# A change to a kernel

A Trainium2 kernel in raw Bass. Each change is traced through the code before it is run; then its result is given, and at the end why.

## The inputs

From the reference program:

~~~python
kernel_name = 'mk_lm_tower_d1_tok_ids256_r4_b7be50'
~~~

The reference program's inputs, by name, type and shape:

~~~text
x: int32 [2, 2048]
L0_tok_ple_table: float32 [32000, 512]
L0_attn_ln_g: float32 [64]
L0_attn_ln_b: float32 [64]
L0_attn_in_w: float32 [256, 64]
L0_attn_conv_w: float32 [128, 4]
L0_attn_conv_b: float32 [128]
L0_attn_out_w: float32 [64, 256]
L0_attn_f_in_w: float32 [256, 128]
L0_attn_f_conv_w: float32 [128, 4]
L0_attn_f_conv_b: float32 [128]
L0_attn_f_xproj_w: float32 [40, 128]
L0_attn_f_dt_w: float32 [128, 8]
L0_attn_f_dt_b: float32 [128]
L0_attn_f_Alog: float32 [128, 16]
L0_attn_f_D: float32 [128]
L0_attn_f_out_w: float32 [128, 128]
L0_attn_b_in_w: float32 [256, 128]
L0_attn_b_conv_w: float32 [128, 4]
L0_attn_b_conv_b: float32 [128]
L0_attn_b_xproj_w: float32 [40, 128]
L0_attn_b_dt_w: float32 [128, 8]
L0_attn_b_dt_b: float32 [128]
L0_attn_b_Alog: float32 [128, 16]
L0_attn_b_D: float32 [128]
L0_attn_b_out_w: float32 [128, 128]
L0_ffn_router_w: float32 [32, 64]
L0_ffn_router_b: float32 [32]
L0_ffn_W1: float32 [32, 64, 16]
L0_ffn_b1: float32 [32, 16]
L0_ffn_W2: float32 [32, 16, 64]
L0_ffn_b2: float32 [32, 64]
~~~

## The kernel

This version passes the check below. Parts that the changes do not touch are left out, as marked.

~~~python
from contextlib import ExitStack
import numpy as np
import concourse.bass as bass
from concourse import mybir
from concourse.alu_op_type import AluOpType as ALU
ACT = mybir.ActivationFunctionType
F32 = mybir.dt.float32
BF16 = mybir.dt.bfloat16
I32 = mybir.dt.int32
AX = mybir.AxisListType.X
P = 128
T = 512
NQ = 4
NR = 4
# ... lines 15 to 18 left out
        self.eng, self.sem, self.k = eng, sem, 0
    def mark(self, ins):
        ins.then_inc(self.sem, 1)
        self.k += 1
    def wait(self):
        self.eng.wait_ge(self.sem, self.k)
# ... lines 25 to 27 left out
def build(nc, ins, out):
    x, table = ins["x"], ins["L0_tok_ple_table"]
    B, L = x.shape
    V, HID = table.shape
    DM = ins["L0_attn_ln_g"].shape[0]
    DH = ins["L0_attn_conv_w"].shape[0]
    NS = ins["L0_attn_f_Alog"].shape[1]
    R = ins["L0_attn_f_dt_w"].shape[1]
    E, _, H = ins["L0_ffn_W1"].shape
    SLICE = 3
    NTOK = B * L
    TILES = NTOK // P
    TB = TILES // B
    TC = T // P
    NCH = NTOK // T
    CB = L // T
    NBLK = E * H // P
    UNITS = 2 * NCH
    PADW = L + 6
    DIRS = ("f", "b")
# ... lines 48 to 50 left out
    def way(u):
        return (u % (2 * CB)) // CB
# ... lines 53 to 75 left out
    dve_nth, pool_nth = {}, {}
# ... lines 77 to 92 left out
    with ExitStack() as ctx:
# ... lines 94 to 96 left out
        def sem(name):
            if name not in sems:
                sems[name] = ctx.enter_context(nc.semaphore(name))
            return sems[name]
        def wait(eng, name, value):
            if value > 0:
                eng.wait_ge(sem(name), value)
        ps = ctx.enter_context(nc.psum_tensor("ps", [P, 8, T], F32))
        bc_dram = nc.dram_tensor("bc_dram", (UNITS, 2 * NS, T), F32, kind="Internal").ap()
        dt_dram = nc.dram_tensor("dt_dram", (UNITS, P, T), F32, kind="Internal").ap()
        du_dram = nc.dram_tensor("du_dram", (UNITS, P, T), F32, kind="Internal").ap()
        ident = sb("ident", [P, P])
# ... lines 109 to 111 left out
        nought = sb("nought", [P, P])
        wT = sb("wT", [P, 16, P])
        Bw = sb("Bw", [P, 2, NR, P])
# ... lines 115 to 118 left out
        skip = sb("skip", [P, 2, P])
        negA = sb("negA", [P, 2, NQ, NR])
        dt_b = sb("dt_b", [P, 2])
# ... lines 122 to 125 left out
        b1 = sb("b1", [P, NBLK])
# ... lines 127 to 141 left out
        dtS = sb("dtS", [P, 2, NQ, T])
        duS = sb("duS", [P, 2, NQ, T])
        repB = sb("repB", [P, 2, 2, T])
        repC = sb("repC", [P, 2, NR, T])
        v_ = sb("v_", [P, T])
        e_ = sb("e_", [P, T])
        l_ = sb("l_", [P, T])
        dt = sb("dt", [P, T])
        du = sb("du", [P, T])
        bc_sb = sb("bc_sb", [2 * NS, T])
        ga = sb("ga", [P, T])
        xc = sb("xc", [P, 2, TC, DM])
        sq = sb("sq", [P, TC, DM])
# ... lines 155 to 175 left out
        conv_w, a = carve(a, 3, 4)
        dir_w, a = carve(a, 2, 2, P)
        taps, a = carve(a, 2, 2, DM)
        dir_taps, a = carve(a, 2, 4, P)
# ... lines 180 to 182 left out
        dskip, a = carve(a, 2)
        dir_ow, a = carve(a, 2, P)
        out_w, a = carve(a, 4 * DM, rows=DM)
        router_w, a = carve(a, DM, rows=E)
        alog, a = carve(a, 2, NQ, NS)
# ... lines 188 to 195 left out
        def conv_wT(d, k):
# ... lines 197 to 202 stand in the diff
        eq_ps = ps[:, ZED, 384:384 + TC * E].rearrange("p (t e) -> p t e", e=E)
# ... lines 204 to 207 left out
        def x_of(u):
            return xr[:, u % 4, :]
# ... lines 210 to 227 left out
            return x0[:, tile:tile + TC, :]
# ... lines 229 to 235 stand in the diff
        for h in range(2):
            first_loads.append((ln_g[DM * h:DM * h + DM], col(A("ln_g"))))
            first_loads.append((ln_b[DM * h:DM * h + DM], col(A("ln_b"))))
        first_loads.append((router_w, F("router_w")))
        for d, n in enumerate(DIRS):
            ld = way_loads[d]
            ld.append((dir_w[:, d], A(n + "_in_w").rearrange("(h c) j -> c h j", h=2)))
            ld.append((conv_w[:, 1 + d, :], A(n + "_conv_w")))
            ld.append((conv_b[:, 1 + d:2 + d], col(A(n + "_conv_b"))))
            ld.append((dt_w[:, d], A(n + "_dt_w")))
# ... lines 246 to 256 stand in the diff
                           F("W1").rearrange("(n e) d h -> d n e h", n=NBLK)))
# ... lines 258 to 264 stand in the diff
        def _(sp):
            sp.dma_start(ids[:], x.rearrange("b (t p) -> (b t) p", p=P)).then_inc(sem("ids_in"), 16)
            with nc.allow_non_contiguous_dma(reason="b1 is 2 KB"):
                for dst, src in first_loads[0::2]:
                    sp.dma_start(dst, src).then_inc(sem("first_in"), 16)
# ... lines 270 to 275 stand in the diff
            def store_dt(u):
                sp.wait_ge(sem("dt_ready"), u + 1)
                sp.dma_start(dt_dram[u], dt[:]).then_inc(sem("dt_in_dram"), 16)
            def store_du(u):
                sp.wait_ge(sem("du_ready"), u + 1)
                sp.dma_start(du_dram[u], du[:]).then_inc(sem("du_in_dram"), 16)
            def spread(dst, rows):
# ... lines 283 to 295 stand in the diff
                if u >= 2:
# ... lines 297 to 303 stand in the diff
                at = NS * of + 4 * r
                return bc_dram[u][at:at + 4].unsqueeze(0).broadcast_to([32, 4, T])
# ... lines 306 to 316 left out
            def store_out(u):
                m = nth(u)
                to = out.rearrange("b (t p) d -> p (b t) d", p=P)[:, tile0(u):tile0(u) + TC, :]
# ... lines 320 to 327 stand in the diff
            store_bc(1)
            load_B(1)
            store_dt(1)
            store_du(1)
# ... lines 332 to 340 stand in the diff
                if u + 2 < UNITS:
# ... lines 342 to 347 left out
                if u + 2 < UNITS:
                    store_dt(u + 2)
# ... lines 350 to 355 stand in the diff
        @block.gpsimd
        def _(pool):
# ... lines 358 to 364 left out
            rows = table.rearrange("v (s d) -> (v s) d", d=DM)
            def gather(t):
                pool.indirect_dma_start(
                    out=x0[:, t, :], out_offset=None, in_=rows,
# ... lines 369 to 379 stand in the diff
                pool.wait_ge(sem(f"duS_in_{u % 2}"), loaded(u))
                pool.wait_ge(sem(f"repB_in_{u % 2}"), B_loaded(u))
                wait(pool, "folded", NR * (u - 1) + r + 1)
                row = repB[:, u % 2, on_pool(u).index(r), :].unsqueeze(1).broadcast_to([P, NQ, T])
                pool.tensor_tensor(st[:, r], duS[:, u % 2], row, ALU.mult).then_inc(sem("dbu_pool"), 1)
            def by_c(u, r):
# ... lines 386 to 390 left out
                row = repC[:, u % 2, r, :].unsqueeze(1).broadcast_to([P, NQ, T])
                pool.tensor_tensor(st[:, r], st[:, r], row, ALU.mult).then_inc(sem("hc_ready"), 1)
            ch.step(pool.memset(maskf, 0.0))
# ... lines 394 to 430 stand in the diff
# ... lines 431 to 435 left out
        def _(pe):
            pe.wait_ge(sem("ident_ready"), 1)
            pe.wait_ge(sem("ids_clamped"), 1)
            pe.transpose(ps[:, 7, 0:TILES], idx_f, ident[0:TILES, 0:TILES]).then_inc(sem("idx_ps"), 1)
# ... lines 440 to 451 stand in the diff
            turn(2, 0, dir_w[:, 0, 1])
# ... lines 453 to 459 stand in the diff
                for d in range(2):
                    turn(4, P * d, dir_ow[:, d])
# ... lines 462 to 470 left out
            def turn_chunk(n):
                pe.wait_ge(sem("u2_ready"), n + 1)
# ... lines 473 to 479 stand in the diff
                mm.then_inc(sem("turned"), 1)
            def x_chunk(n, bank):
                pe.wait_ge(sem("uT_ready"), 2 * n + 2)
                wait(pe, "act_ready", n if n >= CB else min(n, 2))
# ... lines 484 to 490 stand in the diff
# ... lines 491 to 495 left out
# ... lines 496 to 501 stand in the diff
                else:
                    pe.wait_ge(sem("act_ready"), CB + 1 if n == CB - 1 else n + 1)
                    pe.wait_ge(sem("gate_ready"), n)
# ... lines 505 to 507 left out
            def conv(u, bank):
                pe.wait_ge(sem("act_ready"), CB * batch(u) + (CB if way(u) else chunk(u) + 1))
# ... lines 510 to 516 stand in the diff
                    mm = pe.matmul(ps[:, bank, :], conv_wT(way(u), k), act_at(u, 6 - k if way(u) else k),
# ... lines 518 to 522 left out
                    pe.wait_ge(sem("act_ready"), 4)
                    pe.wait_ge(sem("wT_late"), 1)
# ... lines 525 to 531 left out
            def pre(u):
                pe.wait_ge(sem("x_ready"), u + 1)
                wait(pe, "dt_ready", u)
                pe.wait_ge(sem("dtproj_ready"), min(u, 1) + 1)
                pe.matmul(ps[:, PRE, :], dtproj[:, way(u), :], x_of(u), start=True, stop=True) \
                  .then_inc(sem("pre_ps"), 1)
            def sum_dt(u):
                pe.wait_ge(sem("sp_c"), u + 1)
                pe.matmul(ps[:, PRE, :], ident[:], l_[:], start=True, stop=False)
                pe.matmul(ps[:, PRE, :], minus[:], e_[:], start=False, stop=False)
                pe.matmul(ps[:, PRE, :], ident[:], v_[:], start=False, stop=True).then_inc(sem("dt_ps"), 1)
            def bc(u):
                pe.wait_ge(sem("x_ready"), u + 1)
# ... lines 545 to 561 stand in the diff
                        pe.wait_ge(sem("bc_in_sbuf"), 3)
                elif r == 2:
# ... lines 564 to 590 stand in the diff
                    mm = pe.matmul(ps[32 * q:32 * q + 32, Y, :], fold[:], st[:, r, q],
# ... lines 592 to 596 left out
                    pe.wait_ge(sem("bc_in_sbuf"), u + 4)
                elif u + 1 < UNITS:
                    pe.wait_ge(sem("dbu_dve"), dve_nth[u + 1, 1])
                else:
                    pe.wait_ge(sem("dbu_dve"), dve_nth[u, NR - 1])
# ... lines 602 to 606 left out
                    pe.wait_ge(sem("dbu_dve"), dve_nth[u + 1, 2])
# ... lines 608 to 626 left out
                    pe.wait_ge(sem("late_in"), LATE)
# ... lines 628 to 637 left out
                    pe.wait_ge(sem("gate_ready"), NCH)
# ... lines 639 to 645 left out
                        pe.wait_ge(sem("dt_ready"), UNITS)
# ... lines 647 to 676 left out
            def experts_out(u, parts=range(NBLK + 1)):
# ... lines 678 to 681 left out
                for k in parts:
# ... lines 683 to 686 left out
                    for h in range(2):
                        half = slice(h * T // 2, (h + 1) * T // 2)
                        w, src = (w2[:, k, :], hid[:, k, half]) if k < NBLK else (b2[:], ohT[:, half])
# ... lines 690 to 693 left out
            def turn_back(u):
                pe.wait_ge(sem("moe_relu"), nth(u) + 1)
                for g in range(TC // 2):
# ... lines 697 to 743 stand in the diff
# ... lines 744 to 750 left out
                if u - 2 in QUICK:
# ... lines 752 to 758 stand in the diff
# ... lines 759 to 772 left out
                if is_unit(u):
# ... lines 774 to 779 stand in the diff
                    x_chunk(CB + u - 2, LONG)
# ... lines 781 to 849 left out
        def _(sc):
            def exp_ln_tables():
                sc.preload_act_table_set("natural_log_exp_and_others")
            def silu_tables():
                sc.preload_act_table_set("silu_and_others")
# ... lines 855 to 860 left out
            def decay_rates(d):
                sc.wait_ge(sem("alog_ready"), d + 1)
# ... lines 863 to 868 stand in the diff
            def rsqrt(n):
                w = 2 * TC if n < NCH else TC
                sc.wait_ge(sem("ln_var"), n + 1)
                sc.activation(lnr(n, 0, w), stat(n, 8, w), ACT.Ln).then_inc(sem("ln_log"), 1)
                sc.wait_ge(sem("ln_log"), n + 1)
                sc.activation(lnr(n, 1, w), lnr(n, 0, w), ACT.Exp, scale=-0.5).then_inc(sem("ln_rsqrt"), 1)
            def uT_chunk(n):
# ... lines 876 to 882 left out
                                  scale=ln_g[rows, 0:1], bias=ln_b[rows, 0:1]).then_inc(sem("uT_ready"), 1)
            def act_silu(n, bank):
                sc.wait_ge(sem("x_ps"), n + 1)
                at = 3 + (n % CB) * T
                sc.activation(act[:, n // CB, at:at + T], ps[:, bank, :], ACT.Silu, bias=conv_b[:, 0:1]) \
                  .then_inc(sem("act_ready"), 1)
            def gate_silu(n, bank):
                sc.wait_ge(sem("gate_ps"), n + 1)
                sc.activation(gate[:, n * T:n * T + T], ps[:, bank, :], ACT.Silu).then_inc(sem("gate_ready"), 1)
            def conv_silu(u, bank):
                if u >= 4:
                    sc.wait_ge(sem("folded"), NR * (u - 4) + 1)
                    sc.wait_ge(sem("dbu_dve"), dve_nth[u - 4, NR - 1])
                sc.wait_ge(sem("conv_ps"), u + 1)
                sc.activation(x_of(u), ps[:, bank, :], ACT.Silu, bias=conv_b[:, 1 + way(u):2 + way(u)]) \
                  .then_inc(sem("x_ready"), 1)
# ... lines 899 to 903 left out
            def softplus_in(u):
                d = way(u)
                sc.wait_ge(sem("pre_ps"), u + 1)
                wait(sc, "dt_ready", u)
                sc.activation(v_[:], ps[:, PRE, :], ACT.Relu, bias=dt_b[:, d:d + 1]).then_inc(sem("sp_a"), 1)
                sc.activation(e_[:], ps[:, PRE, :], ACT.Abs, bias=dt_b[:, d:d + 1]).then_inc(sem("sp_a"), 1)
            def softplus_exp(u):
                sc.wait_ge(sem("sp_a"), 2 * u + 2)
                sc.activation(e_[:], e_[:], ACT.Exp, scale=-1.0).then_inc(sem("sp_e"), 1)
            def softplus_plus1(u):
                sc.wait_ge(sem("sp_e"), u + 1)
                sc.activation(ps[:, PRE, :], e_[:], ACT.Identity, bias=1.0).then_inc(sem("sp_w"), 1)
            def softplus_ln(u):
                sc.wait_ge(sem("sp_w"), u + 1)
# ... lines 918 to 930 stand in the diff
                elif r == 0 and q == 0:
                    sc.wait_ge(sem(f"dtS_in_{u % 2}"), loaded(u))
                wait(sc, "scanned", scan_nth(u, r, q) - 3)
# ... lines 934 to 961 left out
            def hidden_relu(u, k):
# ... lines 963 to 965 left out
                sc.activation(hid[:, k, :], ps[:, BANKS[u][k] if u in BANKS else LONG, :], ACT.Relu,
                              bias=b1[:, k:k + 1]).then_inc(sem("hidden"), 1)
# ... lines 968 to 970 left out
# ... lines 971 to 977 stand in the diff
                    if u < 3 and v % 2 == 1:
# ... lines 979 to 988 stand in the diff
# ... lines 989 to 993 left out
                    if u != 1 and u + 2 < UNITS:
# ... lines 995 to 1011 stand in the diff
# ... lines 1012 to 1021 left out
                if p == 7:
# ... lines 1023 to 1029 stand in the diff
                if p == 9:
# ... lines 1031 to 1075 left out
            sc.wait_ge(sem("pads_ready"), 1)
            sc.wait_ge(sem("first_in"), FIRST)
            squares(0)
# ... lines 1079 to 1124 stand in the diff
                    dt_out(1)
# ... lines 1126 to 1132 left out
                if p == 11:
                    silu_tables()
                    conv_silu(2, PRE)
# ... lines 1136 to 1150 stand in the diff
            for u in range(1, UNITS):
# ... lines 1152 to 1173 left out
        def _(dve):
# ... lines 1175 to 1183 left out
            dve.tensor_copy(idx[:], ps[:, 7, 0:TILES]).then_inc(sem("idx_ready"), 1)
# ... lines 1185 to 1189 left out
            dve.memset(uT[:, 0:4], 0.0).then_inc(sem("pads_ready"), 1)
# ... lines 1191 to 1194 left out
            ch.wait()
            dve.memset(lnrs[:], 0.0).then_inc(sem("taps_ready"), 1)
# ... lines 1197 to 1207 stand in the diff
            def pick_rates(d):
                logs = alog[:, d].rearrange("p q (r m) -> p (q r) m", m=4)
                ch.step(dve.tensor_tensor(logs, logs, state_of[:].unsqueeze(1).broadcast_to([P, NQ * NR, 4]), ALU.mult))
                dve.tensor_reduce(negA[:, d].rearrange("p q r -> p (q r)"), logs, AX, ALU.add) \
                   .then_inc(sem("alog_ready"), 1)
# ... lines 1213 to 1217 left out
            def norm_centre(n, src):
# ... lines 1219 to 1224 stand in the diff
                if n < NCH:
# ... lines 1226 to 1228 left out
                   .then_inc(sem("ln_var"), 1)
            def norm_newton(n):
                w = 2 * TC if n < NCH else TC
                dve.wait_ge(sem("ln_rsqrt"), n + 1)
                dve.wait_ge(sem("ln_var"), n + 1)
# ... lines 1234 to 1241 left out
            def start_u2(n):
                wait(dve, "turned", n)
                ch.mark(scaled(n, u2d[:, :, 0, :], 1))
                ch.wait()
                scaled(n, u2d[:, :, 1, :], 1).then_inc(sem("u2_ready"), 1)
            def start_residual(n):
                wait(dve, "u_added", n)
                ch.step(scaled(n, u_ps, 0))
                src = x0_of(TC * n)
                dve.tensor_tensor(src, u_ps, src, ALU.add).then_inc(sem("u_added"), 1)
            def log1p_error(u):
                dve.wait_ge(sem("sp_l"), u + 1)
                dve.scalar_tensor_tensor(e_[:], ps[:, PRE, :], -1.0, e_[:], ALU.add, ALU.subtract) \
                   .then_inc(sem("sp_c"), 1)
            def way_b_out():
                dve.wait_ge(sem("wT_ps"), 5)
                ch.mark(dve.tensor_copy(flat(wT[:, 6:10, :]), ps[:, 3, :]))
# ... lines 1259 to 1270 stand in the diff
            def rates(d):
                dve.wait_ge(sem("expA"), d + 1)
                ch.wait()
                dve.tensor_scalar(negA[:, d].rearrange("p q r -> p (q r)"), negA[:, d].rearrange("p q r -> p (q r)"),
                                  -1.0, None, ALU.mult).then_inc(sem("rates_ready"), 1)
            def begin_norm(n):
                dve.wait_ge(sem(f"gathered_{n}"), 16 * TC)
                norm_sum(n, x0_of(TC * n))
# ... lines 1279 to 1292 stand in the diff
                ch.mark(dve.tensor_copy(Bw[:, d].rearrange("p r (k m) -> p r k m", m=4),
                                        wT[:, 15, 2 * NS * d:2 * NS * d + NS].rearrange("p (r m) -> p r m", m=4)
# ... lines 1295 to 1329 stand in the diff
                    if u == 0 and r == 0:
                        pass
                    elif r in on_dve(u):
                        dve.wait_ge(sem("dbu_dve"), dve_nth[u, r])
# ... lines 1334 to 1392 left out
            def between(u, p):
                if p == 0:
                    if norm_b(u) is not None:
                        norm_var(norm_b(u))
                    if is_unit(u):
# ... lines 1398 to 1404 stand in the diff
                if p == 2:
# ... lines 1406 to 1419 left out
# ... lines 1420 to 1425 stand in the diff
# ... lines 1426 to 1461 left out
                    dve.wait_ge(sem("dtproj_ready"), 2)
# ... lines 1463 to 1466 left out
            def first_unit(p):
                if p == 0:
# ... lines 1469 to 1478 stand in the diff
                    input_product(0, 3)
# ... lines 1480 to 1516 left out
def kernel(**inputs):
# ... lines 1518 to 1525 left out
    B, L = inputs["x"].shape
# ... lines 1527 to 1530 left out
~~~

## The check

Each version is built for the chip and then run in the instruction-level simulator with its race detector on. The run must end, and the outputs must be finite and agree with the reference within bounds. A version can fail by a data race, a semaphore race, a deadlock, NaN or inf, wrong values, a read of memory that it has not written, or a refusal by the build. The simulator fills memory that was never written with NaN and refuses most reads of bytes that still belong to an earlier tile.

## Change 1, to the kernel above

~~~diff
--- before.py
+++ after.py
@@ -197,6 +197,9 @@
             return wT[:, 2 + 4 * d + k, :]
         Y, SHORT, PRE, ZED, LONG = 3, 4, 5, 6, 7
         BANKS = {12: (PRE, LONG, PRE, LONG), 13: (PRE, LONG, PRE, LONG), 14: (PRE, 0, 1, 2), 15: (0, 1, 2, Y)}
+        BC_BANKS = {0: 2, 1: LONG}
+        def b_bank(u, r):
+            return Y if (u, r) == (0, 1) else SHORT
         def out_bank(u):
             return SHORT if u == UNITS - 1 else PRE if u in BANKS else LONG
         lg_ps = ps[:, ZED, 256:256 + TC * E].rearrange("p (t e) -> p t e", e=E)
@@ -229,7 +232,7 @@
         A = lambda n: ins["L0_attn_" + n]
         F = lambda n: ins["L0_ffn_" + n]
         col = lambda ap: ap.rearrange("(c a) -> c a", a=1)
-        first_loads, way_loads, late_loads = [], ([], []), []
+        first_loads, way_loads, rest_loads, late_loads = [], ([], []), [], []
         first_loads.append((in_w, A("in_w").rearrange("(h c) j -> c h j", h=2)))
         first_loads.append((conv_w[:, 0, :], A("conv_w")))
         first_loads.append((conv_b[:, 0:1], col(A("conv_b"))))
@@ -246,11 +249,12 @@
             ld.append((xdt[:, d], A(n + "_xproj_w")[0:R, :]))
             ld.append((xbc[:, d], A(n + "_xproj_w")[R:R + 2 * NS, :]))
             ld.append((dt_b[:, d:d + 1], col(A(n + "_dt_b"))))
-            ld.append((dir_ow[:, d], A(n + "_out_w")))
-            ld.append((dskip[:, d:d + 1], col(A(n + "_D"))))
+            rest_loads.append((dskip[:, d:d + 1], col(A(n + "_D"))))
             for q in range(NQ):
                 rows = A(n + "_Alog")[32 * q:32 * q + 32, :]
-                ld.append((alog[:, d, q, :], rows.unsqueeze(1).broadcast_to([32, 4, NS])))
+                rest_loads.append((alog[:, d, q, :], rows.unsqueeze(1).broadcast_to([32, 4, NS])))
+        for d, n in enumerate(DIRS):
+            way_loads[1].append((dir_ow[:, d], A(n + "_out_w")))
         way_loads[1].append((out_w, A("out_w")))
         late_loads.append((router_wT[XR - 1:XR, :], F("router_b").rearrange("(a e) -> a e", a=1)))
         late_loads.append((w1[0:DM].rearrange("d n (e h) -> d n e h", h=H),
@@ -258,7 +262,7 @@
         late_loads.append((b1[:], F("b1").rearrange("e h -> (e h)").rearrange("(n p) -> p n", p=P)))
         late_loads.append((w2[:], F("W2").rearrange("e h d -> (e h) d").rearrange("(n p) d -> p n d", p=P)))
         late_loads.append((b2[:], F("b2")))
-        FIRST, LATE = 16 * len(first_loads), 16 * len(late_loads)
+        FIRST, REST, LATE = 16 * len(first_loads), 16 * len(rest_loads), 16 * len(late_loads)
         WAY = tuple(16 * len(ld) for ld in way_loads)
         block = ctx.enter_context(nc.Block())
         @block.sync
@@ -270,6 +274,8 @@
                 for d in range(2):
                     for dst, src in way_loads[d][0::2]:
                         sp.dma_start(dst, src).then_inc(sem(f"way_in_{d}"), 16)
+                for dst, src in rest_loads:
+                    sp.dma_start(dst, src).then_inc(sem("rest_in"), 16)
             def store_bc(u):
                 sp.wait_ge(sem("bc_in_sbuf"), u + 1)
                 sp.dma_start(bc_dram[u], bc_sb[:]).then_inc(sem("bc_in_dram"), 16)
@@ -283,13 +289,13 @@
                 return sp.dma_start(dst, rows.unsqueeze(1).broadcast_to([32, 4, T]))
             def first_quarter(q):
                 rows = slice(32 * q, 32 * q + 32)
-                sp.wait_ge(sem("dt_in_dram"), 16)
-                spread(dtS[:, 0, q, :], dt_dram[0][rows]).then_inc(sem(f"dt_first_{q}"), 16)
-                sp.wait_ge(sem("du_in_dram"), 16)
-                spread(duS[:, 0, q, :], du_dram[0][rows]).then_inc(sem(f"du_first_{q}"), 16)
+                sp.wait_ge(sem("dt_ready"), 1)
+                spread(dtS[:, 0, q, :], dt[rows]).then_inc(sem(f"dt_first_{q}"), 16)
+                sp.wait_ge(sem("du_ready"), 1)
+                spread(duS[:, 0, q, :], du[rows]).then_inc(sem(f"du_first_{q}"), 16)
             def load_dt(u):
                 wait(sp, "decay_ready", NQ * NR * (u - 1))
-                sp.wait_ge(sem("dt_in_dram"), 16 * (u + 1))
+                sp.wait_ge(sem("dt_in_dram"), 16 * u)
                 for q in range(NQ):
                     spread(dtS[:, u % 2, q, :], dt_dram[u][32 * q:32 * q + 32]).then_inc(sem(f"dtS_in_{u % 2}"), 16)
             def load_du(u):
@@ -297,7 +303,7 @@
                     sp.wait_ge(sem("dbu_dve"), dve_nth[u - 2, NR - 1])
                 if u >= 3:
                     sp.wait_ge(sem("dbu_pool"), pool_nth[u - 2, on_pool(u - 2)[-1]])
-                sp.wait_ge(sem("du_in_dram"), 16 * (u + 1))
+                sp.wait_ge(sem("du_in_dram"), 16 * u)
                 for q in range(NQ):
                     spread(duS[:, u % 2, q, :], du_dram[u][32 * q:32 * q + 32]).then_inc(sem(f"duS_in_{u % 2}"), 16)
             def four_rows(u, of, r):
@@ -320,8 +326,6 @@
                 sp.wait_ge(sem("fin_ready"), m + 1)
                 sp.dma_start(to, fin[:]).then_inc(sem("out_done"), 16)
             store_bc(0)
-            store_dt(0)
-            store_du(0)
             for q in range(NQ):
                 first_quarter(q)
             load_C(0)
@@ -332,9 +336,6 @@
             load_du(1)
             load_dt(1)
             load_C(1)
-            with nc.allow_non_contiguous_dma(reason="b1 is 2 KB"):
-                for dst, src in late_loads:
-                    sp.dma_start(dst, src).then_inc(sem("late_in"), 16)
             for u in range(UNITS):
                 if 2 <= u + 1 < UNITS:
                     load_C(u + 1)
@@ -350,6 +351,10 @@
                     store_du(u + 2)
                     load_du(u + 2)
                     load_dt(u + 2)
+                if u == 1:
+                    with nc.allow_non_contiguous_dma(reason="b1 is 2 KB"):
+                        for dst, src in late_loads:
+                            sp.dma_start(dst, src).then_inc(sem("late_in"), 16)
             store_out(UNITS - 2)
             store_out(UNITS - 1)
             sp.wait_ge(sem("out_done"), 16 * NCH)
@@ -369,11 +374,15 @@
                     in_offset=bass.IndirectOffsetOnAxis(ap=idx[:, t:t + 1], axis=0),
                 ).then_inc(sem(f"gathered_{t // TC}"), 16)
             pool.wait_ge(sem("idx_ready"), 1)
-            for t in range(TC):
+            for t in range(2 * TC):
                 gather(t)
             def dt_times_x(u):
                 pool.wait_ge(sem("dt_ready"), u + 1)
-                wait(pool, "du_in_dram", 16 * u)
+                if u == 1:
+                    for q in range(NQ):
+                        pool.wait_ge(sem(f"du_first_{q}"), 16)
+                else:
+                    pool.wait_ge(sem("du_in_dram"), 16 * (u - 1))
                 pool.wait_ge(sem("x_ready"), u + 1)
                 pool.tensor_tensor(du[:], dt[:], x_of(u), ALU.mult).then_inc(sem("du_ready"), 1)
             def input_product(u, r):
@@ -394,37 +403,25 @@
             fill_where(maskf.rearrange("p n (e h) -> p n e h", h=H),
                        [[-(P // H), NBLK], [-1, P // H], [0, H]], 0, -BIG)
             pool.iota(ranki[:], pattern=[[-1, E]], base=E, channel_multiplier=0).then_inc(sem("consts"), 1)
-            for t in range(TC, 2 * TC):
+            for t in range(2 * TC, TB + 6):
                 gather(t)
-            pool.wait_ge(sem("uT_ready"), 2)
-            for t in range(2 * TC, 3 * TC):
-                gather(t)
-            pool.wait_ge(sem("act_ready"), 1)
-            for t in range(3 * TC, TB):
-                gather(t)
-            pool.wait_ge(sem("x_ready"), 1)
-            for t in range(TB, TB + 4):
+            pool.wait_ge(sem("du_first_0"), 16)
+            for t in range(TB + 6, TILES):
                 gather(t)
             for u in range(UNITS):
                 if u:
                     by_c(u - 1, NR - 1)
-                if u == 1:
-                    dt_times_x(2)
                 if u == 0:
-                    pool.wait_ge(sem(f"dt_first_{NQ - 1}"), 16)
-                    for t in range(TB + 4, TB + 12):
-                        gather(t)
                     dt_times_x(1)
                 if 2 in on_pool(u):
                     input_product(u, 2)
+                if u == 1:
+                    dt_times_x(2)
                 by_c(u, 0)
                 by_c(u, 1)
                 if u + 1 < UNITS:
                     input_product(u + 1, 0)
                 by_c(u, 2)
-                if u == 0:
-                    for t in range(TB + 12, TILES):
-                        gather(t)
                 if 0 < u < UNITS - 2:
                     dt_times_x(u + 2)
             u = UNITS - 1
@@ -440,12 +437,20 @@
             def turn(bank, at, src):
                 k, m = src.shape[0], src.shape[1]
                 return pe.transpose(ps[0:m, bank, at:at + k], src, ident[0:k, 0:k])
+            def write_nought(n, bank):
+                for _ in range(n):
+                    pe.matmul(ps[:, bank, :], nought[:], nought[:].unsqueeze(1).broadcast_to([P, TC, P]),
+                              start=True, stop=True)
+            pe.wait_ge(sem("idx_ready"), 1)
+            pe.wait_ge(sem("pads_ready"), 1)
+            write_nought(2, LONG)
             pe.wait_ge(sem("taps_ready"), 1)
             for s in range(2):
                 turn(0, P * s, flat(taps[:, s]))
             turn(0, 2 * P, in_w[:, 1])
             turn(0, 3 * P, router_w).then_inc(sem("wT_ps"), 1)
-            pe.wait_ge(sem("taps_ready"), 2)
+            write_nought(1, LONG)
+            pe.wait_ge(sem("taps_ready"), 5)
             for k in range(4):
                 mm = turn(1, P * k, dir_taps[:, 0, k])
             mm.then_inc(sem("wT_ps"), 1)
@@ -453,7 +458,7 @@
             turn(2, 2 * P, xbc[:, 0])
             turn(2, 3 * P, dt_w[:, 0]).then_inc(sem("wT_ps"), 1)
             def way_b_weights():
-                pe.wait_ge(sem("taps_ready"), 3)
+                pe.wait_ge(sem("taps_ready"), 9)
                 for k in range(4):
                     mm = turn(3, P * k, dir_taps[:, 1, k])
                 mm.then_inc(sem("wT_ps"), 1)
@@ -473,7 +478,7 @@
                 wait(pe, "uT_ready", 2 * n)
                 if n >= CB:
                     pe.wait_ge(sem("gate_ready"), n if n > CB else CB - 1)
-                if n == 3:
+                if n == 2:
                     pe.wait_ge(sem("bc_in_sbuf"), 2)
                 for t in range(TC):
                     mm = pe.transpose(ps[:, LONG, t * P:t * P + P], flat(u2d[:, t]), ident[:])
@@ -484,7 +489,7 @@
                 if n == 0:
                     pe.wait_ge(sem("wT_copied"), 7)
                 if n == 1:
-                    pe.wait_ge(sem("x_ready"), 1)
+                    pe.wait_ge(sem("gate_ready"), 1)
                 if n == 2:
                     pe.wait_ge(sem("uT_ready"), 8)
                 if n == 3:
@@ -496,6 +501,7 @@
                 mm.then_inc(sem("x_ps"), 1)
             def gate_chunk(n, bank):
                 if n == 0:
+                    pe.wait_ge(sem("uT_ready"), 2)
                     pe.wait_ge(sem("wT_copied"), 7)
                 elif n == 1:
                     pe.wait_ge(sem("x_ready"), 4)
@@ -510,7 +516,7 @@
                 if bank == PRE:
                     pe.wait_ge(sem("dt_ready"), u)
                 elif u == 1:
-                    pe.wait_ge(sem("dtproj_ready"), 2)
+                    pe.wait_ge(sem("x_ready"), 1)
                 elif u == 3:
                     pe.wait_ge(sem("act_ready"), 3)
                 for k in range(4):
@@ -545,17 +551,17 @@
                 if u >= 2:
                     pe.wait_ge(sem("dbu_dve"), dve_nth[u - 2, 1 if u > 2 else NR - 1])
                 elif u:
-                    pe.wait_ge(sem("uT_ready"), 6)
+                    pe.wait_ge(sem("uT_ready"), 4)
                 else:
-                    pe.wait_ge(sem("wT_late"), 1)
-                pe.matmul(ps[0:2 * NS, LONG if u == 1 else SHORT, :], wT[:, 15, 2 * NS * way(u):2 * NS * way(u) + 2 * NS], x_of(u),
+                    pe.wait_ge(sem("dtproj_ready"), 2)
+                pe.matmul(ps[0:2 * NS, BC_BANKS.get(u, SHORT), :], wT[:, 15, 2 * NS * way(u):2 * NS * way(u) + 2 * NS], x_of(u),
                           start=True, stop=True).then_inc(sem("bc_ps"), 1)
             def b_rows(u, r):
                 if r == 0:
-                    pe.wait_ge(sem("bc_in_sbuf"), 1)
+                    pe.wait_ge(sem("wT_late"), 1)
                     pe.wait_ge(sem("rows_ready"), 1)
                 elif r == 1 and u == 0:
-                    pe.wait_ge(sem("dbu_dve"), dve_nth[u, 0])
+                    pe.wait_ge(sem("wT_late"), 1)
                 elif r == 1:
                     pe.wait_ge(sem("dbu_dve"), dve_nth[u - 1, NR - 1])
                     if u == 1:
@@ -564,27 +570,24 @@
                     if u:
                         pe.wait_ge(sem("gated"), u)
                     else:
-                        pe.wait_ge(sem("dbu_dve"), dve_nth[u, 1])
+                        pe.wait_ge(sem("dbu_dve"), dve_nth[u, 0])
                 elif u:
                     pe.wait_ge(sem("x0_added"), u)
                 else:
                     pe.wait_ge(sem("dbu_dve"), dve_nth[u, 2])
-                pe.matmul(ps[:, SHORT, :], Bw[:, way(u), r, :], x_of(u), start=True, stop=True) \
+                pe.matmul(ps[:, b_bank(u, r), :], Bw[:, way(u), r, :], x_of(u), start=True, stop=True) \
                   .then_inc(sem("b_ps"), 1)
             def skip_product(u):
                 if u:
                     pe.wait_ge(sem("yz_ready"), u)
                 else:
-                    pe.wait_ge(sem("wT_late"), 1)
+                    pe.wait_ge(sem("dbu_dve"), dve_nth[0, 1])
+                    pe.wait_ge(sem("skips_ready"), 2)
                 pe.matmul(ps[:, Y, :], skip[:, way(u), :], x_of(u), start=True, stop=False, skip_group_check=True)
             def add_nought(n, start=False):
                 for _ in range(n):
                     pe.matmul(ps[:, Y, :], nought[:], flat(Bw[:, 0]),
                               start=start, stop=False, skip_group_check=True)
-            def write_nought(n, bank):
-                for _ in range(n):
-                    pe.matmul(ps[:, bank, :], nought[:], nought[:].unsqueeze(1).broadcast_to([P, TC, P]),
-                              start=True, stop=True)
             def sum_states(u, r):
                 pe.wait_ge(sem("hc_ready"), NR * u + r + 1)
                 for q in range(NQ):
@@ -697,47 +700,49 @@
                     mm = pe.transpose(ps[:, out_bank(u), T // 2 + g * P:T // 2 + g * P + P], moeT[:, g * P:g * P + P],
                                       ident[:])
                 mm.then_inc(sem("moe_turned"), 1)
+            write_nought(1, LONG)
             dt_weights(0, 7)
             way_b_weights()
-            write_nought(1, 0)
+            write_nought(1, LONG)
             turn_chunk(0)
+            write_nought(1, 1)
+            x_chunk(0, 1)
+            gate_chunk(0, 0)
+            turn_chunk(1)
+            conv(0, 1)
+            x_chunk(1, 0)
+            pre(0)
             dt_weights(1, 9)
-            write_nought(1, 0)
-            x_chunk(0, 1)
-            write_nought(1, 0)
-            conv(0, 1)
-            pre(0)
             bc(0)
-            write_nought(2, 0)
-            turn_chunk(1)
-            gate_chunk(0, 0)
+            conv(1, 1)
             b_rows(0, 0)
-            x_chunk(1, 1)
-            turn_chunk(2)
-            conv(1, 2)
             pre(1)
             bc(1)
-            skip_product(0)
-            add_nought(3)
+            write_nought(2, Y)
+            turn_chunk(2)
+            write_nought(2, Y)
             turn_chunk(3)
             b_rows(0, 1)
             sum_dt(1)
+            b_rows(0, 2)
             x_chunk(2, LONG)
-            b_rows(0, 2)
             x_chunk(3, ZED)
+            skip_product(0)
+            add_nought(1)
             conv(2, PRE)
             b_rows(0, 3)
             sum_states(0, 0)
             zed(0, ZED, 0)
             conv(3, LONG)
             pre(2)
+            bc(2)
             sum_states(0, 1)
-            bc(2)
             b_rows(1, 1)
+            add_nought(2)
             sum_dt(2)
             for u in range(1, UNITS):
                 second, third = u - 1 in ENDS, u - 2 in ENDS
-                if u + 2 < UNITS:
+                if u > 1 and u + 2 < UNITS:
                     pre(u + 2)
                 if u - 2 in QUICK:
                     turn_normed(u - 2)
@@ -752,7 +757,9 @@
                     logits(u - 2)
                 if u + 2 < UNITS:
                     bc(u + 2)
-                if u + 2 < UNITS:
+                if u == 1:
+                    pre(3)
+                if u > 1 and u + 2 < UNITS:
                     sum_dt(u + 2)
                 if is_unit(u - 1):
                     sum_states(u - 1, 3)
@@ -774,6 +781,8 @@
                     skip_product(u)
                 if is_unit(u - 1):
                     partial(u - 1)
+                if u == 1:
+                    sum_dt(3)
                 if third:
                     hidden(ENDS[u - 2], 3)
                 if 2 <= u <= CB + 1:
@@ -863,6 +872,15 @@
                 sc.activation(negA[:, d], negA[:, d], ACT.Exp).then_inc(sem("expA"), 1)
             def out_of_psum(dst, src, name="wT_copied"):
                 sc.activation(dst, src, ACT.Copy).then_inc(sem(name), 1)
+            def first_abs():
+                sc.wait_ge(sem("sp_a"), 1)
+                sc.activation(e_[:], ps[:, PRE, :], ACT.Abs, bias=dt_b[:, 0:1]).then_inc(sem("sp_a"), 1)
+            def first_plus1():
+                sc.wait_ge(sem("sp_e"), 1)
+                sc.activation(ga[:], e_[:], ACT.Identity, bias=1.0).then_inc(sem("sp_w"), 1)
+            def first_ln():
+                sc.wait_ge(sem("sp_w"), 1)
+                sc.activation(l_[:], ga[:], ACT.Ln).then_inc(sem("sp_l"), 1)
             def squares(n):
                 sc.wait_ge(sem("centred"), n + 1)
                 sc.activation(sq[:], xc[:, n % 2], ACT.Square).then_inc(sem("squared"), 1)
@@ -918,13 +936,17 @@
                 sc.activation(l_[:], ps[:, PRE, :], ACT.Ln).then_inc(sem("sp_l"), 1)
             def dt_out(u):
                 sc.wait_ge(sem("dt_ps"), u)
-                wait(sc, "dt_in_dram", 16 * u)
+                if u == 1:
+                    for q in range(NQ):
+                        sc.wait_ge(sem(f"dt_first_{q}"), 16)
+                else:
+                    sc.wait_ge(sem("dt_in_dram"), 16 * (u - 1))
                 sc.wait_ge(sem("du_ready"), u)
                 sc.activation(dt[:], ps[:, PRE, :], ACT.Copy).then_inc(sem("dt_ready"), 1)
             def bc_out(u):
                 sc.wait_ge(sem("bc_ps"), u + 1)
                 wait(sc, "bc_in_dram", 16 * u)
-                sc.activation(bc_sb[:], ps[0:2 * NS, LONG if u == 1 else SHORT, :], ACT.Copy).then_inc(sem("bc_in_sbuf"), 1)
+                sc.activation(bc_sb[:], ps[0:2 * NS, BC_BANKS.get(u, SHORT), :], ACT.Copy).then_inc(sem("bc_in_sbuf"), 1)
             def decay(u, r, q):
                 if u == 0 and r == 0:
                     sc.wait_ge(sem(f"dt_first_{q}"), 16)
@@ -971,7 +993,7 @@
             def burst(u):
                 if 2 <= u <= CB + 1:
                     act_silu(CB + u - 2, LONG)
-                if u + 3 < UNITS:
+                if 1 != u < UNITS - 3:
                     conv_silu(u + 3, PRE)
                 for v in zeds(u):
                     z_silu(v, ZED)
@@ -979,10 +1001,24 @@
                         gate_silu((v + 1) // 2 if u == 1 else 3, LONG)
                     elif u == 1:
                         gate_silu(2, LONG)
+                if u == 1:
+                    conv_silu(4, PRE)
                 if 2 <= u <= CB + 1:
                     gate_silu(CB + u - 2, LONG)
                 if u + 3 < UNITS:
                     exp_ln_tables()
+            def second_unit(p):
+                if p == 3:
+                    dt_out(2)
+                if p == 4:
+                    softplus_in(3)
+                if p == 5:
+                    softplus_exp(3)
+                if p == 6:
+                    softplus_plus1(3)
+                    softplus_ln(3)
+                if p == 10:
+                    dt_out(3)
             def between(u, p):
                 if p == 0:
                     if u - 2 in QUICK:
@@ -995,17 +1031,15 @@
                         softplus_in(u + 2)
                     if u != 1 and u + 2 < UNITS:
                         softplus_exp(u + 2)
-                    if u == 1:
-                        dt_out(2)
-                        softplus_in(u + 2)
-                        softplus_exp(u + 2)
-                    if u + 2 < UNITS:
+                    if u != 1 and u + 2 < UNITS:
                         softplus_plus1(u + 2)
-                    if u + 2 < UNITS:
+                    if u != 1 and u + 2 < UNITS:
                         softplus_ln(u + 2)
                 if p == 2:
                     if u + 2 < UNITS:
                         bc_out(u + 2)
+                if u == 1:
+                    second_unit(p)
                 if p == 3:
                     if norm_b(u) is not None:
                         rsqrt(norm_b(u))
@@ -1023,7 +1057,7 @@
                     if 2 <= u <= CB + 1:
                         uT_chunk(CB + u - 2)
                 if p == 8:
-                    if u + 2 < UNITS:
+                    if u != 1 and u + 2 < UNITS:
                         dt_out(u + 2)
                     if u - 2 in QUICK:
                         choice_mask(u - 2)
@@ -1079,46 +1113,44 @@
             rsqrt(0)
             sc.wait_ge(sem("dtproj_ps"), 1)
             out_of_psum(dtproj[:, 0, :], ps[:, PRE, 2 * P:3 * P], "dtproj_ready")
-            decay_rates(0)
             sc.wait_ge(sem("wT_ps"), 6)
             out_of_psum(dt_wT[:, 1], ps[0:R, 2, P:2 * P])
             out_of_psum(wT[:, 15, 2 * NS:4 * NS], ps[:, 2, 0:2 * NS])
             uT_chunk(0)
+            rsqrt(1)
             silu_tables()
             act_silu(0, 1)
+            gate_silu(0, 0)
+            uT_chunk(1)
+            conv_silu(0, 1)
+            act_silu(1, 0)
+            exp_ln_tables()
+            first_abs()
+            softplus_exp(0)
+            first_plus1()
+            first_ln()
             sc.wait_ge(sem("dtproj_ps"), 2)
             out_of_psum(dtproj[:, 1, :], ps[:, 2, 2 * P:3 * P], "dtproj_ready")
-            squares(1)
-            conv_silu(0, 1)
+            bc_out(0)
+            silu_tables()
+            conv_silu(1, 1)
             exp_ln_tables()
-            squares(2)
-            rsqrt(1)
-            softplus_in(0)
-            softplus_exp(0)
-            softplus_plus1(0)
-            softplus_ln(0)
+            decay_rates(0)
+            decay_rates(1)
             rsqrt(2)
-            bc_out(0)
-            decay_rates(1)
-            uT_chunk(1)
-            silu_tables()
-            gate_silu(0, 0)
-            act_silu(1, 1)
-            uT_chunk(2)
-            squares(3)
-            conv_silu(1, 2)
-            exp_ln_tables()
             rsqrt(3)
-            sc.wait_ge(sem("rates_ready"), 1)
+            sc.wait_ge(sem("rates_ready"), 2)
             def first_unit(p):
+                if p == 0:
+                    bc_out(1)
+                    softplus_in(1)
                 if p == 1:
-                    softplus_in(1)
-                    bc_out(1)
+                    uT_chunk(2)
+                    softplus_exp(1)
                 if p == 2:
-                    softplus_exp(1)
                     softplus_plus1(1)
+                    softplus_ln(1)
                 if p == 3:
-                    softplus_ln(1)
                     uT_chunk(3)
                 if p == 5:
                     keep_last(0, 0)
@@ -1136,15 +1168,15 @@
                     z_silu(0, ZED)
                     conv_silu(3, LONG)
                     exp_ln_tables()
+                if p == 12:
+                    bc_out(2)
+                    softplus_in(2)
                 if p == 13:
                     keep_last(0, 2)
-                    softplus_in(2)
+                    softplus_exp(2)
                 if p == 14:
-                    softplus_exp(2)
                     softplus_plus1(2)
-                if p == 15:
                     softplus_ln(2)
-                    bc_out(2)
             for p in range(NR * NQ):
                 decay(0, p // NQ, p % NQ)
                 first_unit(p)
@@ -1197,11 +1229,12 @@
             def way_taps(d):
                 dve.wait_ge(sem(f"way_in_{d}"), WAY[d])
                 for k in range(4):
-                    ch.mark(dve.tensor_scalar(dir_taps[:, d, k, :], dir_w[:, d, 0, :],
-                                              conv_w[:, 1 + d, k:k + 1], None, ALU.mult))
-                ch.wait()
-                dve.tensor_scalar(skip[:, d, :], ident[:], dskip[:, d:d + 1], None, ALU.mult) \
-                   .then_inc(sem("taps_ready"), 1)
+                    dve.tensor_scalar(dir_taps[:, d, k, :], dir_w[:, d, 0, :],
+                                      conv_w[:, 1 + d, k:k + 1], None, ALU.mult).then_inc(sem("taps_ready"), 1)
+            def skips():
+                for d in range(2):
+                    dve.tensor_scalar(skip[:, d, :], ident[:], dskip[:, d:d + 1], None, ALU.mult) \
+                       .then_inc(sem("skips_ready"), 1)
             def fold_and_states():
                 ch.mark(dve.tensor_reduce(fold[:], ident[:].rearrange("p (d m) -> p d m", m=4), AX, ALU.add))
                 ch.step(dve.tensor_reduce(state_of[:], ident[:].rearrange("p (d m) -> p m d", m=4), AX, ALU.add))
@@ -1219,6 +1252,10 @@
                 ch.wait()
                 dve.scalar_tensor_tensor(xc[:, n % 2], wide(stat(n, 0, TC)), -1.0 / DM, src, ALU.mult, ALU.add) \
                    .then_inc(sem("centred"), 1)
+            def norm_square(n):
+                dve.wait_ge(sem("centred"), n + 1)
+                wait(dve, "ln_var", n)
+                dve.tensor_tensor(sq[:], xc[:, n % 2], xc[:, n % 2], ALU.mult).then_inc(sem("squared"), 1)
             def norm_var(n):
                 dve.wait_ge(sem("squared"), n + 1)
                 ch.step(dve.tensor_reduce(stat(n, 4, TC), sq[:], AX, ALU.add))
@@ -1259,12 +1296,19 @@
                 ch.mark(dve.tensor_copy(flat(wT[:, 12:15, :]), ps[:, 4, 0:3 * P]))
                 ch.wait()
                 dve.tensor_copy(wT[:, 11, :], ps[:, 4, 3 * P:4 * P]).then_inc(sem("wT_late"), 1)
-            def first_softplus():
-                log1p_error(0)
+            def first_softplus_in():
+                dve.wait_ge(sem("pre_ps"), 1)
+                dve.tensor_scalar(v_[:], ps[:, PRE, :], dt_b[:, 0:1], 0.0, ALU.add, ALU.max) \
+                   .then_inc(sem("sp_a"), 1)
+            def first_softplus_out():
+                dve.wait_ge(sem("sp_e"), 1)
+                dve.tensor_tensor(v_[:], v_[:], e_[:], ALU.add).then_inc(sem("sp_ve"), 1)
+                dve.wait_ge(sem("sp_ve"), 1)
+                dve.wait_ge(sem("sp_w"), 1)
+                dve.scalar_tensor_tensor(e_[:], ga[:], -1.0, v_[:], ALU.add, ALU.subtract).then_inc(sem("sp_c"), 1)
                 dve.wait_ge(sem("sp_c"), 1)
-                dve.tensor_tensor(l_[:], l_[:], e_[:], ALU.subtract).then_inc(sem("sp_log1p"), 1)
-                dve.wait_ge(sem("sp_log1p"), 1)
-                dve.tensor_tensor(dt[:], v_[:], l_[:], ALU.add).then_inc(sem("dt_ready"), 1)
+                dve.wait_ge(sem("sp_l"), 1)
+                dve.tensor_tensor(dt[:], l_[:], e_[:], ALU.subtract).then_inc(sem("dt_ready"), 1)
                 dve.wait_ge(sem("dt_ready"), 1)
                 dve.wait_ge(sem("x_ready"), 1)
                 dve.tensor_tensor(du[:], dt[:], x_of(0), ALU.mult).then_inc(sem("du_ready"), 1)
@@ -1279,14 +1323,17 @@
                 norm_centre(n, x0_of(TC * n))
             fold_and_states()
             way_taps(0)
-            pick_rates(0)
             way_taps(1)
-            pick_rates(1)
             begin_norm(0)
             norm_var(0)
             norm_newton(0)
             start_u2(0)
             start_residual(0)
+            begin_norm(1)
+            norm_square(1)
+            norm_var(1)
+            norm_newton(1)
+            start_u2(1)
             way_b_out()
             dve.wait_ge(sem("wT_copied"), 9)
             for d in range(2):
@@ -1295,35 +1342,38 @@
                                         .unsqueeze(2).broadcast_to([P, NR, 32, 4])))
             ch.wait()
             dve.memset(zero[:], 0.0).then_inc(sem("rows_ready"), 1)
-            rates(0)
-            begin_norm(1)
-            norm_var(1)
+            start_residual(1)
             begin_norm(2)
+            norm_square(2)
+            norm_var(2)
+            begin_norm(3)
+            first_softplus_in()
+            norm_square(3)
+            first_softplus_out()
+            norm_var(3)
+            dve.wait_ge(sem("rest_in"), REST)
+            pick_rates(0)
+            pick_rates(1)
+            skips()
             ch.mark(dve.tensor_scalar(minus[:], ident[:], -1.0, None, ALU.mult))
             ch.mark(dve.memset(xfT[DM:XR], 1.0))
             ch.mark(dve.memset(w1[XR - 1:XR], 0.0))
             ch.mark(dve.memset(router_wT[DM:DM + E, :], 0.0))
-            norm_newton(1)
-            start_u2(1)
-            start_residual(1)
-            norm_var(2)
-            first_softplus()
-            norm_newton(2)
-            start_u2(2)
-            start_residual(2)
-            begin_norm(3)
-            norm_var(3)
-            rates(1)
             dve.wait_ge(sem("consts"), 1)
             ch.mark(dve.tensor_copy(rank[:], ranki[:]))
             ch.mark(dve.tensor_copy(w1[DM:DM + E], maskf))
+            rates(0)
+            rates(1)
+            dve.wait_ge(sem("ln_log"), 4)
+            norm_newton(2)
+            start_u2(2)
             ch.wait()
             def input_product(u, r):
                 if u:
                     dve.wait_ge(sem(f"duS_in_{u % 2}"), loaded(u))
                 dve.wait_ge(sem("b_ps"), dve_nth[u, r])
                 wait(dve, "folded", NR * (u - 1) + r + 1)
-                row = ps[:, SHORT, :].unsqueeze(1).broadcast_to([P, NQ, T])
+                row = ps[:, b_bank(u, r), :].unsqueeze(1).broadcast_to([P, NQ, T])
                 dve.tensor_tensor(st[:, r], duS[:, u % 2], row, ALU.mult).then_inc(sem("dbu_dve"), 1)
             def scan(u, r, q):
                 if q == 0:
@@ -1398,7 +1448,7 @@
                         input_product(u, 1)
                     if is_unit(u) and 2 in on_dve(u):
                         input_product(u, 2)
-                    if u + 2 < UNITS:
+                    if u != 1 and u + 2 < UNITS:
                         log1p_error(u + 2)
                     if u - 2 in QUICK:
                         best_expert(u - 2)
@@ -1420,6 +1470,9 @@
                 if p == 5:
                     if is_unit(u - 1):
                         by_gate(u - 1)
+                if p == 7:
+                    if u == 1:
+                        log1p_error(3)
                 if p == 7:
                     if u - 1 in ENDS:
                         best_expert(ENDS[u - 1])
@@ -1469,10 +1522,11 @@
                     norm_newton(3)
                     start_u2(3)
                 if p == 2:
+                    start_residual(2)
+                if p == 3:
                     log1p_error(1)
+                    input_product(0, 1)
                     start_residual(3)
-                if p == 3:
-                    input_product(0, 1)
                 if p == 5:
                     input_product(0, 2)
                 if p == 8:
~~~

### Trace

1. Hunks in order.
 - `BC_BANKS`, `b_bank`: bc(0) goes to bank 2, bc(1) to LONG (7). b_rows(0,1) goes to Y (3).
 - Loads: `dskip` and `alog` move to `rest_loads` (`rest_in`), and `dir_ow` moves to `way_loads[1]`.
 - SP: unit 0's dt/du go SBUF to SBUF, `dt_in_dram`/`du_in_dram` lose one store, and the late loads move to u == 1.
 - Pool: gathers are regrouped, and `dt_times_x` gets new waits and a new place.
 - PE: `write_nought` is moved, `taps_ready` thresholds become 5 and 9, and the startup, b_rows, skip_product, pre(3) and sum_dt(3) are reordered.
 - ScalarE: `first_abs/first_plus1/first_ln` through `ga`, a new startup order, and `second_unit`.
 - VectorE: `skips`, `norm_square`, the split first softplus, and a new startup order.

2. Sizes. `BANKS` keys 12 to 15 and `out_bank` give UNITS = 16, NCH = 8, CB = 4, TC = 4, TB = 16, TILES = 32. Gathers run 0-7, 8-21, 22-31, so each tile is gathered once and each `gathered_n` reaches 64.

3. Do the DRAM counts still match? The first store is now store_dt(1), so after store_dt(u) the count is 16u, and `load_dt` waits `16 * u`. For dt_out(2) the wait is 16, meaning store 1 has read dt. For dt_out(1) the readers are the four `dt_first_q` DMAs and the du product, and both are waited for (`du_ready` 1). For dt_times_x(1) the four `du_first_q` are waited for; for u = 15 the wait is 16*14, the store of 14. The counts close.

4. `taps_ready`: the lnrs memset makes 1, then four increments per way make 5 and 9, all on VectorE. `dir_ow` for both ways is now in WAY[1], which VectorE waits for before the increments that reach 9, and PE turns `dir_ow` after 9. `rest_in` is waited for before `pick_rates` and `skips`, and skip_product(0) waits `skips_ready` 2. It closes.

5. `nought` is now read after `pads_ready` 1. Its memset is in left-out lines, so whether it precedes that increment is not shown. LONG held the index transpose, whose VectorE read is covered by `idx_ready` 1.

6. Startup banks.
 - `write_nought(1, 1)` and x_chunk(0,1) reuse bank 1 after `dt_weights(0, 7)`. The argument fits the `wT_copied` 7 that x_chunk(0) itself waits for, but the body is left out.
 - gate_chunk(0,0) waits `uT_ready` 2 and `wT_copied` 7. x_chunk(1,0) reuses bank 0 after `gate_ready` 1.
 - conv(0,1) needs `act_ready` 1, so bank 1 was read. conv(1,1) needs `x_ready` 1, so conv_silu(0,1) has read it.
 - bc(0) in bank 2 waits `dtproj_ready` 2, the last bank 2 copy on ScalarE.
 - bc(1) in LONG waits `uT_ready` 4, and turn_chunk(2) waits `bc_in_sbuf` 2.

7. Can Y collide? Bank 3 was read by `way_b_out`; b_rows(0,0) has waited `wT_late` before `write_nought(2, Y)`. b_rows(0,1) writes Y, input_product(0,1) reads it through the same `b_bank`, and skip_product(0) with `start=True` waits `dve_nth[0, 1]`. add_nought then adds zeros without start. SHORT is handed from r = 0 to r = 2 by `dve_nth[u, 0]`, and on to r = 3 by `dve_nth[u, 2]`. No collision.

8. First softplus. VectorE raises `sp_a` to 1; first_abs waits for 1 and makes 2; exp waits for 2. Two engines increment, but in a fixed order. `ga` = 1 + e, v = v + e, then e = (ga - 1) - v and dt = ln(ga) - e = v + ln w + (e - (w - 1)): the same formula as before. `sp_ve`, `sp_w`, `sp_c` and `sp_l` guard the inputs. Overwriting e_ is safe since `sp_w` follows first_plus1's read. softplus_in(1) waits `dt_ready` 1, after the last reads of v_, e_ and PRE. Every operand starts at partition 0, and VectorE has one PSUM input.

9. Norm rotation. xc has two slots. begin_norm(2) follows start_residual(0), and begin_norm(3) follows start_residual(1). Norms 2 and 3 then hold both slots until p == 2 and p == 3. `sq` is rewritten only after `ln_var` n. `squared` gets 1 from ScalarE, then 2 to 4 from VectorE, each after the previous norm_var. The slot count behind `stat` and `lnr` is left out; two would suffice, and the added wait on `ln_log` 4 precedes norm_newton(2).

10. Deadlock at startup? ScalarE runs uT 0, rsqrt 1, act 0, gate 0, uT 1, conv 0, act 1. PE runs turn 0, x 0, gate 0, turn 1, conv 0, x 1: the same order. u2 1 needs rsqrt(1), issued before act_silu(0). first_abs needs `sp_a` 1 from VectorE, which by then needs only `wT_copied` 9 (copied before uT_chunk(0)), Pool gathers 0 to 15 and its own norms. decay_rates waits `alog_ready`, issued after first_softplus_out, whose ScalarE inputs come earlier. rates wait `expA`; `ln_log` 4 comes from rsqrt(3), after decay_rates, and needs only `ln_var` 4. Then `rates_ready` 2 releases the decays. No cycle.

11. Unit 0. ScalarE p0 waits bc_ps 2 and pre_ps 2, and pre(1) needs only `dt_ready` 1. turn_chunk(2) needs u2 3, issued by VectorE before its loop, and `bc_in_sbuf` 2 from p0. ScalarE's ln at p2 precedes log1p_error(1) at VectorE's p3. b_rows(0,1) waits for nothing later than turn_chunk(3), which needs u2 4 (p1 or before) and uT 6 (p1). bc_out(2) at p12 needs bc(2), which waits `dve_nth[0, 3]` and `x_ready` 3 from p11. It moves.

12. Unit 1. dt_out(2) at p3 needs sum_dt(2) and `du_ready` 2. PE pre(3) waits `dt_ready` 3, softplus_in(3) follows at p4, ln at p6, log1p_error(3) at p7, sum_dt(3), and dt_out(3) at p10. dt_out(3) needs `du_ready` 3: dt_times_x(2) stands ahead of by_c(1,0) on Pool. It also needs `dt_in_dram` 32 from SP's u = 0 trip. Pool's dt_times_x(3) follows by_c(1,2) and waits `dt_ready` 4.

13. Does burst(1) deadlock? conv(4, PRE) waits `dt_ready` 4, produced at p10, and conv_silu(4) in burst(1) waits for conv(4). If burst(1) ran before p10 the two would wait on each other. The line calling `burst` is left out; conv_silu(4) is moved to the burst's end, and `second_unit(p)` is called ahead of the later branches of the same p. A call at p 10 or later is safe. The printed lines do not settle it.

14. Aliasing: `alog` and `dskip` are carved, loaded and read later than before, while duS[:, 0], dtS[:, 0] and gathers 8 to 31 are written earlier. The carve base is left out, so an overlap is neither shown nor excluded.

15. SBUF-source spread: the source is `dt[rows]` with 32 partitions in dim 0 and a step 0 in the free dims. The Trainium skill's DMA page lets a source repeat, and dim 0 alone steps partitions. Legal.

16. Late loads: SP reaches them after load_dt(3), which hangs on `dt_ready` 4 in unit 1. The first printed use is behind `late_in`, LATE. No cycle shows.

17. Weighing: every count, bank handover and engine order in the printed lines closes. What remains rests on unseen lines, among them the burst position, the carve base and nought's memset. The riskiest new access is b_rows(0,1) in Y, closed by skip_product(0)'s wait on `dve_nth[0, 1]`. The forecast is a pass.

Verdict before the run: it passes the check (chance of passing: 71 in 100).

### Result

The version passed the check. It also gave the right result on a Trainium2 chip.

## Why change 1 passed

A near version deadlocked:

~~~text
DeadlockException: Deadlock detected!
simulate(): machine quiescent with 22 timeline(s) still parked — deadlock:
  core 0 I-1256: parked on SemWait { wait: SyncWait { sync_type: semaphore, id: 180, ant_name: Some("x0_added"), wait_mode: sem_ge_imm, wait_value: Some(1), wait_reg: None }, receive_overhead_ns: 29 }
  core 0 I-131: parked on SemWait { wait: SyncWait { sync_type: semaphore, id: 109, ant_name: Some("du_ready"), wait_mode: sem_ge_imm, wait_value: Some(3), wait_reg: None }, receive_overhead_ns: 0 }
[cut]
~~~

From that version to this one:

~~~diff
--- before.py
+++ after.py
@@ -416,10 +416,10 @@
                 if 2 in on_pool(u):
                     input_product(u, 2)
+                if u == 1:
+                    dt_times_x(2)
                 by_c(u, 0)
                 by_c(u, 1)
                 if u + 1 < UNITS:
                     input_product(u + 1, 0)
-                if u == 1:
-                    dt_times_x(2)
                 by_c(u, 2)
                 if 0 < u < UNITS - 2:
~~~

The riskiest spot is where Pool issues `dt_times_x(2)` in the trip u == 1. Change 1 moves it later, to just after `input_product(u, 2)`, and it must still precede `input_product(u + 1, 0)`, that is `input_product(2, 0)`.

That call waits `duS_in_0` for `loaded(u)`. The fill is SP's `load_du(2)`, issued after `store_du(2)`, which waits `du_ready` 3. The third `du_ready` increment is `dt_times_x(2)` itself (unit 0's comes from VectorE, unit 1's from Pool). Pool issues in order, so the product must come first.

The near version placed `dt_times_x(2)` behind `input_product(u + 1, 0)`: Pool waits for duS, SP for `du_ready` 3, and that increment stands behind Pool's wait. The message's I-131, parked on `du_ready` 3, is likely `store_du(2)`; `dt_out(3)` waits for the same value, and the message does not name the engine. I-1256 on `x0_added` 1 is likely `b_rows(1, 3)`, held downstream.

The passing order holds. `dt_times_x(2)` needs `dt_ready` 3, `du_in_dram` 16 and `x_ready` 3, none from a later Pool instruction. For later units, `dt_times_x(u + 2)` ends one trip and `input_product` for that unit comes in the next. The rule comes from the code; the message agrees.

The trace in hindsight. The forecast was right. Step 12 decided it in part: it placed `dt_times_x(2)` ahead of by_c(1,0) and tied `du_ready` 3 to dt_out(3), but missed the shorter cycle through `store_du(2)`, `load_du(2)` and Pool's `duS_in_0` wait.

Step 10 is false in "by then needs only `wT_copied` 9": before `sp_a` 1 VectorE also waits `turned` 1 in `start_u2(1)`, `wT_ps` 5 in `way_b_out` and `pre_ps` 1 in `first_softplus_in`. None closes a cycle, since the run ended; pre(0) needs `x_ready` 1 and `dtproj_ready` 1, both issued earlier on ScalarE.

Step 11 is false in "pre(1) needs only `dt_ready` 1": `pre` also waits `x_ready` 2 and `dtproj_ready` 2. Both are issued on ScalarE before p0, by `conv_silu(1, 1)` and the copy into `dtproj[:, 1, :]`, so the step's conclusion stands.

Steps 5, 9, 13 and 14 rested on left-out lines. For these inputs the pass settles that nought is written in time, that stat and lnr slots suffice, that burst(1) does not block, and that any carve overlap does no harm.

To carry over. When a producer is moved along an in-order queue, follow its result through every other engine and DMA back to that queue, and check that no earlier instruction there waits on it; here `dt_times_x(2)` feeds `input_product(2, 0)` through a store and a load on SP.
